# A change to a kernel

A Trainium2 kernel in Tile. Each change is traced through the code before it is run; then its result is given, and at the end why.

## The reference

~~~python
import numpy as np
import jax
import jax.numpy as jnp
def _softmax(x, axis=-1):
    return jax.nn.softmax(x, axis=axis)
def _gelu(x):
    return jax.nn.gelu(x, approximate=True)
def _silu(x):
    return jax.nn.silu(x)
def _sigmoid(x):
    return jax.nn.sigmoid(x)
def _layernorm(x, axis=-1, eps=1e-05):
    m = jnp.mean(x, axis=axis, keepdims=True)
    v = jnp.var(x, axis=axis, keepdims=True)
    return (x - m) / jnp.sqrt(v + eps)
def _scatter_add(tgt, idx, src, axis=0):
    return tgt.at[idx].add(src)
def _segment_sum(src, seg, n):
    return jax.ops.segment_sum(src, seg, n)
kernel_name = 'mk_adaln_d1_jaxref_r8_9aa6c8'
def setup_inputs(seed: int=0):
    np.random.seed(seed)
    _w = jnp.asarray
    def _L0_attn_setup():
        import jax, jax.numpy as jnp
        from jax import lax
        import numpy as np
        D_MODEL = 256
        D_INNER = 256
        D_STATE = 64
        NH = 32
        HEADDIM = D_INNER // NH
        D_CONV = 4
        CONV_DIM = D_INNER + 2 * NH * D_STATE
        IN_DIM = 2 * D_INNER + 2 * NH * D_STATE + NH
        B_SZ, L_SEQ = (2, 128)
        def segsum(a):
            T = a.shape[-1]
            strict = jnp.tril(jnp.ones((T, T), bool), -1)
            X = jnp.where(strict, a[..., :, None], 0.0)
            S = jnp.cumsum(X, axis=-2)
            keep = jnp.tril(jnp.ones((T, T), bool))
            return jnp.where(keep, S, -jnp.inf)
        key = jax.random.key(seed)
        ks = jax.random.split(key, 5)
        s = 0.02
        return {'u': jax.random.normal(ks[0], (B_SZ, L_SEQ, D_MODEL), jnp.float32), 'W_in': jax.random.normal(ks[1], (IN_DIM, D_MODEL), jnp.float32) * s, 'conv_w': jax.random.normal(ks[2], (CONV_DIM, 1, D_CONV), jnp.float32) * 0.2, 'conv_b': jnp.zeros((CONV_DIM,), jnp.float32), 'z_bias': jnp.zeros((D_INNER,), jnp.float32), 'D': jnp.ones((NH,), jnp.float32), 'W_out': jax.random.normal(ks[3], (D_MODEL, D_INNER), jnp.float32) * s}
    _L0_attn_in = _L0_attn_setup()
    def _L0_ffn_setup():
        import jax, jax.numpy as jnp
        import numpy as np
        B, S, D, H = (4, 256, 256, 1024)
        def fwht(x):
            orig_shape = x.shape
            n = orig_shape[-1]
            x = x.reshape(-1, n)
            h = 1
            while h < n:
                xb = x.reshape(-1, n // (2 * h), 2, h)
                a = xb[:, :, 0, :]
                b = xb[:, :, 1, :]
                x = jnp.stack([a + b, a - b], axis=2).reshape(-1, n)
                h *= 2
            scale = jnp.asarray(1.0 / np.sqrt(n), dtype=x.dtype)
            return (x * scale).reshape(orig_shape)
        key = jax.random.key(seed)
        kx, k1, k2, k3 = jax.random.split(key, 4)
        x = jax.random.normal(kx, (B, S, D), dtype=jnp.float32)
        W1 = jax.random.normal(k1, (H, D), dtype=jnp.float32) * (1.0 / np.sqrt(D))
        W2 = jax.random.normal(k2, (D, H), dtype=jnp.float32) * (1.0 / np.sqrt(H))
        W3 = jax.random.normal(k3, (H, D), dtype=jnp.float32) * (1.0 / np.sqrt(D))
        return {'x': x, 'W1': W1, 'W2': W2, 'W3': W3}
    _L0_ffn_in = _L0_ffn_setup()
    _L0_c = _w((lambda *s: np.random.randn(*s).astype(np.float32) * 0.05)(4, 256))
    _L0_wmod = _w((lambda *s: np.random.randn(*s).astype(np.float32) * 0.05)(256, 6 * 256) * 256 ** (-0.5))
    _d = {'L0_attn_u': _L0_attn_in['u'], 'L0_attn_W_in': _L0_attn_in['W_in'], 'L0_attn_conv_w': _L0_attn_in['conv_w'], 'L0_attn_conv_b': _L0_attn_in['conv_b'], 'L0_attn_z_bias': _L0_attn_in['z_bias'], 'L0_attn_D': _L0_attn_in['D'], 'L0_attn_W_out': _L0_attn_in['W_out'], 'L0_ffn_W1': _L0_ffn_in['W1'], 'L0_ffn_W2': _L0_ffn_in['W2'], 'L0_ffn_W3': _L0_ffn_in['W3'], 'L0_c': _L0_c, 'L0_wmod': _L0_wmod}
    _x0 = _d['L0_attn_u']
    _d['L0_attn_u'] = jax.random.normal(jax.random.fold_in(jax.random.key(seed), 1), (4, 512, 256), dtype=_x0.dtype)
    del _x0
    return _d
def reference(L0_attn_u, L0_attn_W_in, L0_attn_conv_w, L0_attn_conv_b, L0_attn_z_bias, L0_attn_D, L0_attn_W_out, L0_ffn_W1, L0_ffn_W2, L0_ffn_W3, L0_c, L0_wmod):
    def _L0_attn_ref(u, W_in, conv_w, conv_b, z_bias, D, W_out):
        import jax, jax.numpy as jnp
        from jax import lax
        import numpy as np
        D_MODEL = 256
        D_INNER = 256
        D_STATE = 64
        NH = 32
        HEADDIM = D_INNER // NH
        D_CONV = 4
        CONV_DIM = D_INNER + 2 * NH * D_STATE
        IN_DIM = 2 * D_INNER + 2 * NH * D_STATE + NH
        B_SZ, L_SEQ = (2, 128)
        def segsum(a):
            T = a.shape[-1]
            strict = jnp.tril(jnp.ones((T, T), bool), -1)
            X = jnp.where(strict, a[..., :, None], 0.0)
            S = jnp.cumsum(X, axis=-2)
            keep = jnp.tril(jnp.ones((T, T), bool))
            return jnp.where(keep, S, -jnp.inf)
        b, l, _ = u.shape
        proj = u @ W_in.T
        xBC, z, A_log = jnp.split(proj, [CONV_DIM, CONV_DIM + D_INNER], axis=-1)
        xc = lax.conv_general_dilated(xBC.transpose(0, 2, 1), conv_w, (1,), [(D_CONV - 1, 0)], feature_group_count=CONV_DIM)
        xBC = (xc + conv_b[None, :, None]).transpose(0, 2, 1)
        x, Bm, Cm = jnp.split(xBC, [D_INNER, D_INNER + NH * D_STATE], axis=-1)
        x = x.reshape(b, l, NH, HEADDIM)
        Bm = Bm.reshape(b, l, NH, D_STATE)
        Cm = Cm.reshape(b, l, NH, D_STATE)
        a = -jax.nn.softplus(A_log).transpose(0, 2, 1)
        Lm = jnp.exp(segsum(a))
        M = jnp.einsum('blhn,bshn,bhls->bhls', Cm, Bm, Lm)
        y = jnp.einsum('bhls,bshp->blhp', M, x)
        y = y + D[None, None, :, None] * x
        y = y.reshape(b, l, D_INNER)
        out = y * jax.nn.silu(z + z_bias) @ W_out.T
        return out
    def _L0_ffn_ref(x, W1, W2, W3):
        import jax, jax.numpy as jnp
        import numpy as np
        B, S, D, H = (4, 256, 256, 1024)
        def fwht(x):
            orig_shape = x.shape
            n = orig_shape[-1]
            x = x.reshape(-1, n)
            h = 1
            while h < n:
                xb = x.reshape(-1, n // (2 * h), 2, h)
                a = xb[:, :, 0, :]
                b = xb[:, :, 1, :]
                x = jnp.stack([a + b, a - b], axis=2).reshape(-1, n)
                h *= 2
            scale = jnp.asarray(1.0 / np.sqrt(n), dtype=x.dtype)
            return (x * scale).reshape(orig_shape)
        up_gate = jnp.einsum('bsd,hd->bsh', x, W1)
        up_lin = jnp.einsum('bsd,hd->bsh', x, W3)
        hidden = jax.nn.silu(up_gate) * up_lin
        hidden = fwht(hidden)
        out = jnp.einsum('bsh,dh->bsd', hidden, W2)
        return out
    x = L0_attn_u
    mod = (_silu(L0_c) @ L0_wmod).reshape(L0_c.shape[0], 6, 1, -1)
    sa, ca, ga, sb, cb, gb = (mod[:, 0], mod[:, 1], mod[:, 2], mod[:, 3], mod[:, 4], mod[:, 5])
    ga = (2 * (ga >= 0) - 1) * jnp.maximum(jnp.abs(ga), 0.25)
    gb = (2 * (gb >= 0) - 1) * jnp.maximum(jnp.abs(gb), 0.25)
    h = _layernorm(x, axis=-1) * (1 + ca) + sa
    x = x + ga * _L0_attn_ref(h, L0_attn_W_in, L0_attn_conv_w, L0_attn_conv_b, L0_attn_z_bias, L0_attn_D, L0_attn_W_out)
    h = _layernorm(x, axis=-1) * (1 + cb) + sb
    x = x + gb * _L0_ffn_ref(h, L0_ffn_W1, L0_ffn_W2, L0_ffn_W3)
    return x
_drawn_inputs = setup_inputs
def setup_inputs(seed=0):
    import zlib
    import numpy as np
    out = dict(_drawn_inputs(seed))
    spreads = {'L0_attn_conv_b': (0.0, 0.1), 'L0_attn_z_bias': (0.0, 0.1), 'L0_attn_D': (1.0, 0.2)}
    factors = {}
    for name, (base, spread) in spreads.items():
        noise = np.random.default_rng([zlib.crc32(name.encode()), seed]).standard_normal(out[name].shape)
        drawn = base * np.exp(spread * noise) if base else spread * noise
        out[name] = jnp.asarray(drawn.astype(out[name].dtype))
    for name, factor in factors.items():
        out[name] = (out[name] * factor).astype(out[name].dtype)
    return out
~~~

## The kernel

This version passes the check below.

~~~python
from contextlib import ExitStack
import ml_dtypes
import numpy as np
import concourse.bacc as bacc
import concourse.bass as bass
import concourse.tile as tile
from concourse import mybir
from concourse.bass_utils import run_bass_kernel_spmd
F32 = mybir.dt.float32
F32R = mybir.dt.float32r
BF16 = mybir.dt.bfloat16
AF = mybir.ActivationFunctionType
ALU = mybir.AluOpType
PSUM = bass.MemoryType.PSUM
DRAM = bass.MemoryType.DRAM
NB, S, DM = 4, 512, 256
NH, HD = 32, 8
Q = 64
NC = S // Q
HF = 1024
EPS = 1e-5
BF = ml_dtypes.bfloat16
def mamba_ffn(tc, ctx, u, c_t, wmod, win_t, cw, cb, zb, dsk, wo_t, w13_t, w2_t,
              k_ident, k_reset, k_dl, k_dr, k_had, out):
    nc = tc.nc
    ve, ac, gp, pe = nc.vector, nc.scalar, nc.gpsimd, nc.tensor
    E = ctx.enter_context
    NL = 6
    E(tc.manual_schedule(engines={mybir.EngineType.SP}))
    const = E(tc.tile_pool(name="const", bufs=1))
    wk = E(tc.tile_pool(name="wk", bufs=2))
    dram = E(tc.tile_pool(name="dram", bufs=1, space=DRAM))
    ps_p = E(tc.tile_pool(name="ps_p", bufs=3, space=PSUM))
    ps_m = E(tc.tile_pool(name="ps_m", bufs=3, space=PSUM))
    ps_1 = E(tc.tile_pool(name="ps_1", bufs=1, space=PSUM))
    later, now = {}, [0]
    def after(steps, fn, *args):
        later.setdefault(now[0] + steps, []).append(lambda: fn(*args))
    def tick(k):
        now[0] = k
        for fn in later.pop(k, []):
            fn()
    def cload(src, shape, name, eng=nc.scalar):
        t = const.tile(shape, F32, name=name)
        eng.dma_start(t, src)
        return t
    def work(shape, name, tag, bufs=2, dtype=F32):
        return wk.tile(shape, dtype, name=name, tag=tag, bufs=bufs)
    def mtile(shape, name):
        return ps_m.tile(shape, F32, name=name, tag="m")
    def ptile(name):
        return ps_p.tile([128, S], F32, name=name, tag="p")
    def load_x(which, b, src):
        t = work([128, 4, DM], f"x{which}{b}", "x", 1)
        nc.sync.dma_start(t, src)
        return t
    def tok_rows(ap):
        return ap.rearrange("(t p) d -> p t d", p=128)
    x_in = {0: load_x(0, 0, tok_rows(u[0]))}
    c_sb = cload(c_t.rearrange("(k p) b -> p k b", p=128), [128, 2, NB], "c_sb")
    ident = cload(k_ident, [128, 128], "ident")
    msc = const.tile([128, 8, NB], F32, name="msc")
    gdr = dram.tile([NB, 2, DM], F32, name="gdr")
    th = const.tile([128, 2, NB], F32, name="th")
    ac.activation(th, c_sb, AF.Tanh, scale=0.5)
    sc = const.tile([128, 2, NB], F32, name="sc")
    ve.scalar_tensor_tensor(sc, th, 1.0, c_sb, ALU.add, ALU.mult)
    ve.tensor_scalar(sc, sc, 0.5, None, ALU.mult)
    def load_mod(grp, eng, *tag):
        t = wms[grp] = work([128, 2, DM], f"wm{grp}", *tag)
        eng.dma_start(t, wmod[:, DM * grp : DM * grp + DM].rearrange("(k p) c -> p k c", p=128))
        return t
    wms = {}
    for grp in (0, 1):
        load_mod(grp, nc.scalar, "bt", 6)
    def modulation(which):
        pm = mtile([128, 4, NB], f"pm{which}")
        for w in range(2):
            wm = wms[3 * which + w]
            for k in range(2):
                for kk in range(2):
                    pe.matmul(pm[:, 2 * w + k], wm[:, kk, 128 * k : 128 * k + 128], sc[:, kk],
                              start=(kk == 0), stop=(kk == 1))
        ve.tensor_copy(msc[:, 4 * which : 4 * which + 2], pm[:, 0:2])
        ve.tensor_scalar(msc[:, 4 * which + 2 : 4 * which + 4], pm[:, 2:4], 1.0, None, ALU.add)
    def gates():
        pg = mtile([128, 512], "pg")
        for n, grp in enumerate((2, 5)):
            wm = wms[grp]
            for kk in range(2):
                pe.matmul(pg[:NB, 256 * n : 256 * n + 256], sc[:, kk], wm[:, kk],
                          start=(kk == 0), stop=(kk == 1))
        gr = work([NB, 512], "gr", "l", NL)
        sg = work([NB, 512], "sg", "l", NL)
        ve.tensor_scalar(sg, pg[:NB], 0.0, 2.0, ALU.is_ge, ALU.mult)
        ac.activation(gr, pg[:NB], AF.Abs)
        ve.tensor_scalar(gr, gr, 0.25, None, ALU.max)
        ve.scalar_tensor_tensor(gr, sg, -1.0, gr, ALU.add, ALU.mult)
        after(2, nc.sync.dma_start, gdr, gr.rearrange("b (n d) -> b n d", n=2))
    modulation(0)
    def load_gate(which, b):
        t = work([128, DM], f"gate{which}{b}", "gate")
        nc.sync.dma_start(t, bass.AP(gdr.tensor, gdr.offset + (2 * b + which) * DM, [[0, 128], [1, DM]]))
        return t
    reset = cload(k_reset, [128, 128], "reset")
    cw_sb = cload(cw, [128, 34, 4], "cw_sb")
    cb_sb = cload(cb, [128, 34], "cb_sb")
    zb_sb = cload(zb, [128, 2], "zb_sb")
    d_sb = cload(dsk, [128, 2], "d_sb")
    hzb = const.tile([128, 2], F32, name="hzb")
    gp.tensor_scalar(hzb, zb_sb, 0.5, None, ALU.mult)
    neghalf = const.tile([128, 4], F32, name="neghalf")
    gp.memset(neghalf, -0.5)
    xpad = const.tile([128, 2, NC, 4, 32], F32, name="xpad")
    sts = [const.tile([128, NC - 1, 4, 32], F32, name=f"sts{pp}") for pp in range(2)]
    xwz = const.tile([128, 4, 4, 2, 2, 16], F32, name="xwz")
    for t in [xpad, xwz] + sts:
        gp.memset(t, 0.0)
    dls = [const.tile([94, 8, 128], BF16, name=f"dl{n}") for n in range(2)]
    drs = [const.tile([94, 4, S], BF16, name=f"dr{n}") for n in range(2)]
    for t in dls:
        nc.scalar.dma_start(t, k_dl.unsqueeze(1).to_broadcast([94, 8, 128]))
    for t in drs:
        nc.scalar.dma_start(t, k_dr.unsqueeze(1).to_broadcast([94, 4, S]))
    def fetch(src, c0, width, name, tag="stage", bufs=3):
        ts = []
        for k in range(2):
            t = work([128, width], f"{name}{k}_{c0}", tag, bufs)
            nc.sync.dma_start(t, src[128 * k : 128 * k + 128, c0 : c0 + width])
            ts.append(t)
        return ts
    def split(dst, c0, width, ts):
        for k, t in enumerate(ts):
            d = dst[:, :, k, c0 : c0 + width]
            ve.tensor_copy(d[:, 0], t)
            gp.tensor_tensor(d[:, 1], t, d[:, 0].bitcast(F32), ALU.subtract)
    wa = const.tile([128, 2, 32], F32, name="wa")
    nc.sync.dma_start(wa, win_t[:, 512:544].rearrange("(k p) c -> p k c", p=128))
    wxz = {}
    wo = const.tile([128, 2, 2, DM], F32R, name="wo")
    wq = {}
    def fetch_quad(n, half, **kw):
        return fetch(win_t[:, 544 + 1024 * n : 544 + 1024 * n + 1024], 512 * half, 512, f"wq{n}", **kw)
    def split_quad(n, half, ts):
        if half == 0:
            wq[n] = work([128, 2, 2, 1024], f"wq{n}", "wq", 2, F32R)
        split(wq[n], 512 * half, 512, ts)
    def load_quad(n, half):
        split_quad(n, half, fetch_quad(n, half))
    def fetch_xz(i, **kw):
        return fetch(win_t[:, 256 * i : 256 * i + 256], 0, 256, f"wxz{i}", **kw)
    def split_xz(i, ts):
        wxz[i] = work([128, 2, 2, 256], f"wxz{i}", "wxz", 1, F32R)
        split(wxz[i], 0, 256, ts)
    def load_wo():
        for k in range(2):
            st = work([128, 512], f"wo{k}", "stage", 3)
            nc.sync.dma_start(st[:, :DM], wo_t[128 * k : 128 * k + 128])
            ve.tensor_scalar(st[:, :DM], st[:, :DM], 0.5, None, ALU.mult)
            ve.tensor_copy(wo[:, 0, k], st[:, :DM])
            gp.tensor_tensor(wo[:, 1, k], st[:, :DM], wo[:, 0, k].bitcast(F32), ALU.subtract)
    w2d = dram.tile([128, 8, 2, DM], F32, name="w2d")
    had = cload(k_had, [128, 128], "had")
    w2s = {}
    def prepare_w2(cc):
        src, dst = [work([128, 8, 64], f"w2{v}{cc}", "stage", 3) for v in "ab"]
        nc.sync.dma_start(src, w2_t[cc])
        for h in (1, 2, 4):
            v = "p (x two h) d -> p two x h d"
            s_, d_ = src.rearrange(v, two=2, h=h), dst.rearrange(v, two=2, h=h)
            ve.tensor_tensor(d_[:, 0], s_[:, 0], s_[:, 1], ALU.add)
            gp.tensor_tensor(d_[:, 1], s_[:, 0], s_[:, 1], ALU.subtract)
            src, dst = dst, src
        w2s[cc] = src
    def finish_w2(cc):
        src = w2s.pop(cc)
        ph = mtile([128, 8, 64], f"hd{cc}")
        pe.matmul(ph, had, src, start=True, stop=True)
        hi, lo = [work([128, 8, 64], f"w2{v}{cc}", "stage", 3, F32R) for v in ("hi", "lo")]
        ac.activation(hi, ph, AF.Copy)
        ve.tensor_tensor(lo, ph, hi.bitcast(F32), ALU.subtract)
        for v, t in enumerate((hi, lo)):
            after(1, nc.sync.dma_start, w2d[:, :, v, 64 * cc : 64 * cc + 64], t.bitcast(F32))
    PASSES = ((0, 0), (0, 1), (1, 0))
    def proj(ps, w, c0, ht):
        n = 0
        for k in range(2):
            for a, b in PASSES:
                pe.matmul(ps, w[:, a, k, c0 : c0 + 128], ht[k][:, b], start=(n == 0), stop=(n == 5))
                n += 1
    def normalize(b, which, x):
        mv = work([128, 4, 2], f"mv{which}{b}", "mv")
        rs = work([128, 4], f"rs{which}{b}", "rs")
        xn = work([128, 4, DM], f"xn{which}{b}", "xn", 1)
        for t in range(4):
            bs = work([128, 6], f"bs{which}{b}{t}", "bs")
            ve.bn_stats(bs, x[:, t])
            ve.bn_aggr(mv[:, t], bs)
        ve.tensor_scalar(rs, mv[:, :, 1], EPS, None, ALU.add)
        gp.tensor_tensor(rs, rs, neghalf, ALU.pow)
        for t in range(4):
            ve.tensor_scalar(xn[:, t], x[:, t], mv[:, t, 0:1], rs[:, t : t + 1], ALU.subtract, ALU.mult)
        return xn
    def modulate(b, which, xn):
        full, hts = [], []
        for k in range(2):
            pt = mtile([128, S], f"pt{which}{b}{k}")
            for t in range(4):
                pe.transpose(pt[:, 128 * t : 128 * t + 128], xn[:, t, 128 * k : 128 * k + 128], ident)
            sh = msc[:, 4 * which + k, b : b + 1]
            scl = msc[:, 4 * which + 2 + k, b : b + 1]
            f = work([128, S], f"hf{which}{b}{k}", "hf")
            ht = work([128, 2, S], f"ht{which}{b}{k}", "ht", 6, F32R)
            ac.activation(ht[:, 0], pt, AF.Identity, bias=sh, scale=scl)
            ve.tensor_scalar(f, pt, scl, sh, ALU.mult, ALU.add)
            ve.tensor_tensor(ht[:, 1], f, ht[:, 0].bitcast(F32), ALU.subtract)
            full.append(f)
            hts.append(ht)
        return full, hts
    def spill(name, tiles):
        d = dram.tile([128, 2, 2, S], F32, name=name)
        for k in range(2):
            after(2, nc.sync.dma_start, d[:, k], tiles[k].bitcast(F32))
        return d
    def refill(name, d):
        ts = []
        for k in range(2):
            t = work([128, 2, S], f"{name}{k}", "ht", 6, F32R)
            gp.dma_start(t, d[:, k])
            ts.append(t)
        return ts
    ht, htd, h2d, x2d, ygd = {}, {}, {}, {}, {}
    wdec, p_dr, p_dr3, p_end = {}, {}, {}, {}
    xns, fulls, phss, dfs = {}, {}, {}, {}
    def prologue(b, part):
        if part == 0:
            if b not in x_in:
                x_in[b] = load_x(0, b, tok_rows(u[b]))
            xns[b] = normalize(b, 0, x_in.pop(b))
        elif part == 1:
            fulls[b], ht[0, b] = modulate(b, 0, xns.pop(b))
            htd[b] = spill(f"htd{b}", ht[0, b])
        elif part == 2:
            full = fulls.pop(b)
            pa = mtile([128, 128], f"pa{b}")
            for k in range(2):
                for t in range(4):
                    pe.matmul(pa[32 * t : 32 * t + 32], wa[:, k], full[k][:, 128 * t : 128 * t + 128],
                              start=(k == 0), stop=(k == 1), skip_group_check=True, tile_position=(0, 32 * t))
            e = work([128, 128], f"spe{b}", "spe", 1)
            at = work([128, 128], f"at{b}", "at", 1)
            ac.activation(e, pa, AF.Abs)
            ve.tensor_scalar(at, pa, 0.0, -1.0, ALU.max, ALU.mult)
            ac.activation(e, e, AF.Exp, scale=-1.0)
            ac.activation(e, e, AF.Ln, bias=1.0)
            ve.tensor_tensor(at, at, e, ALU.subtract)
            phs = phss[b] = work([128, 128], f"phs{b}", "phs", 1)
            ve.tensor_tensor_scan(phs, reset, at, 0.0, ALU.mult, ALU.add)
            parts = work([128, 3, 128], f"parts{b}", "parts", 1, BF16)
            rest = work([128, 128], f"rest{b}", "at", 1)
            ve.tensor_copy(parts[:, 0], phs)
            ve.tensor_tensor(rest, phs, parts[:, 0], ALU.subtract)
            ve.tensor_copy(parts[:, 1], rest)
            ve.tensor_tensor(parts[:, 2], rest, parts[:, 1], ALU.subtract)
            p_dr3[b] = dram.tile([NH, 3, S], BF16, name=f"p3{b}")
            p_dr[b] = dram.tile([NH, S], F32, name=f"pd{b}")
            p_end[b] = dram.tile([NH, NC], F32, name=f"pend{b}")
            for t in range(4):
                nc.sync.dma_start(p_dr3[b][:, :, 128 * t : 128 * t + 128], parts[32 * t : 32 * t + 32])
            after(1, write_sums, b, phs)
        elif part == 3:
            phs = phss.pop(b)
            df = dfs[b] = work([128, 128], f"df{b}", "df", 1)
            p_c = phs.rearrange("p (c l) -> p c l", l=Q)
            ve.tensor_tensor(df.rearrange("p (c l) -> p c l", l=Q), p_c[:, :, Q - 1 :].to_broadcast([128, 2, Q]),
                             p_c, ALU.subtract)
            ac.activation(df, df, AF.Exp)
        else:
            pw = mtile([128, 128], f"pw{b}")
            pe.transpose(pw, dfs.pop(b), ident)
            wdec[b] = const.tile([128, 4, NH], F32, name=f"wd{b}")
            ac.activation(wdec[b].rearrange("p t h -> p (t h)"), pw, AF.Copy)
    def write_sums(b, phs):
        for t in range(4):
            nc.sync.dma_start(p_dr[b][:, 128 * t : 128 * t + 128], phs[32 * t : 32 * t + 32])
            nc.sync.dma_start(p_end[b][:, 2 * t : 2 * t + 2], phs[32 * t : 32 * t + 32, Q - 1 :: Q])
    def conv(ps, tl, dst):
        w = cw_sb[:, tl]
        ac.activation(dst, ps, AF.Identity, bias=cb_sb[:, tl : tl + 1], scale=w[:, 3:4])
        v = work([128, S], "cv", "cv", 3)
        ac.activation(v, ps, AF.Copy, scale=w[:, 0:1])
        ve.scalar_tensor_tensor(dst[:, 1:], ps[:, : S - 1], w[:, 2:3], dst[:, 1:], ALU.mult, ALU.add)
        ve.scalar_tensor_tensor(dst[:, 2:], ps[:, : S - 2], w[:, 1:2], dst[:, 2:], ALU.mult, ALU.add)
        gp.tensor_tensor(dst[:, 3:], dst[:, 3:], v[:, : S - 3], ALU.add)
    units = [(i, b) for i in range(2) for b in range(NB)]
    NP = 64
    def where(k):
        i, b = units[k // 8]
        return i, b, (k // 4) % 2, k % 4
    lts, bcs, ccs, bts, exs, xcs, xds, dcs, stt, pys, zts = {}, {}, {}, {}, {}, {}, {}, {}, {}, {}, {}
    def load_d(m):
        n, pp = divmod(m, 2)
        i, b = units[n]
        t = p_dr3[b]
        if pp == 0:
            for part in range(3):
                src = bass.AP(t.tensor, t.offset + (16 * i * 3 + part) * S, [[Q, NC], [3 * S, 16], [1, Q]])
                nc.sync.dma_start(dls[n % 2][64 + 8 * part : 72 + 8 * part], src)
        src = bass.AP(t.tensor, t.offset + (16 * i + 2 * pp) * 3 * S, [[S, 6], [12 * S, 4], [1, S]])
        nc.sync.dma_start(drs[pp][88:94], src)
    def prep_l(k):
        i, b, pp, g = where(k)
        pl = mtile([128, S], f"pl{k}")
        pe.matmul(pl, dls[k // 8 % 2][:, 2 * g + pp], drs[pp][:, g], start=True, stop=True)
        lts[k] = work([128, S], f"l{k}", "l", NL)
        ac.activation(lts[k], pl, AF.Exp)
    def project(k):
        i, b, pp, g = where(k)
        w = wq[2 * i + pp]
        tl = 2 + 8 * (2 * i + pp) + 2 * g
        for half, (dct, nm, nb) in enumerate(((bcs, "bc", 3), (ccs, "cc", 8))):
            pb = ptile(f"p{nm}{k}")
            proj(pb, w, 256 * g + 128 * half, ht[i, b])
            dct[k] = work([128, S], f"{nm}{k}", nm, nb)
            conv(pb, tl + half, dct[k])
    def attend(k):
        bc, cc, lt = bcs.pop(k), ccs[k], lts[k]
        pg = mtile([128, S], f"pG{k}")
        for c in range(NC):
            for j in range(2):
                r, l = slice(64 * j, 64 * j + 64), slice(Q * c, Q * c + Q)
                pe.matmul(pg[r, l], bc[r, l], cc[r, l], start=True, stop=True)
        ve.tensor_tensor(lt, pg, lt, ALU.mult)
        pt = mtile([128, 4, 128], f"bT{k}")
        for t in range(4):
            pe.transpose(pt[:, t], bc[:, 128 * t : 128 * t + 128], ident)
        bts[k] = work([128, 4, 128], f"bt{k}", "bt", 6)
        ac.activation(bts[k], pt, AF.Copy)
    def x_part1(n):
        i, b = units[n]
        ex = work([128, S], f"ex{n}", "ex")
        nc.sync.dma_start(ex, bass.AP(p_dr[b].tensor, p_dr[b].offset + 16 * i * S, [[S, 16], [0, 8], [1, S]]))
        ac.activation(ex, ex, AF.Exp)
        exs[n] = ex
        de = work([128, 16, NC], f"de{n}", "de", 1)
        for pp in range(2):
            nc.sync.dma_start(de[:, 8 * pp : 8 * pp + 8].rearrange("p (g j) c -> p g (j c)", j=2),
                              bass.AP(p_end[b].tensor, p_end[b].offset + (16 * i + 2 * pp) * NC,
                                      [[0, 128], [4 * NC, 4], [1, 2 * NC]]))
        ac.activation(de, de, AF.Exp)
        ve.memset(de[:, :, 0:1], 0.0)
        dc = dcs[n] = work([128, 16, HD, NC], f"dc{n}", "dc", 1)
        ac.activation(dc, de.unsqueeze(2).to_broadcast([128, 16, HD, NC]), AF.Copy)
        px = ptile(f"px{n}")
        proj(px, wxz[i], 0, ht[i, b])
        xcs[n] = work([128, S], f"xc{n}", "xc")
        conv(px, i, xcs[n])
    def x_part2(n):
        xds[n] = []
        for hf in range(2):
            xd = work([128, 4, 2, Q], f"xd{n}{hf}", "xd", 2)
            xch = xcs[n][:, 256 * hf : 256 * hf + 256].rearrange("p (c l) -> p c l", l=Q)
            ac.activation(xd, xch.unsqueeze(2).to_broadcast([128, 4, 2, Q]), AF.Copy)
            xds[n].append(xd)
    def x_part3(n):
        i, b = units[n]
        for hf, xd in enumerate(xds.pop(n)):
            pt = mtile([128, 4, 128], f"xt{n}{hf}")
            for c in range(4):
                pe.transpose(pt[:, c], xd[:, c].rearrange("p r l -> p (r l)"), ident)
            for pp in range(2):
                for j in range(2):
                    o = 8 * (2 * pp + j)
                    src = pt[64 * j : 64 * j + 64].rearrange("p c (g x) -> p c g x", g=4)[:, :, :, o : o + 8]
                    ve.tensor_copy(xpad[64 * j : 64 * j + 64, pp, 4 * hf : 4 * hf + 4, :, o : o + 8], src)
            for q in range(2):
                sl = slice(64 * q, 64 * q + 64)
                for t in range(2):
                    tt = 2 * hf + t
                    src = pt[sl, 2 * t + q].rearrange("p (a h x) -> p a h x", h=2, x=8)
                    dst = xwz[sl, tt, :, :, q].rearrange("p g a (h x) -> p (g a) h x", x=8)
                    wv = wdec[b][sl, tt, 16 * i : 16 * i + 16].rearrange("p (a h) -> p a h", h=2)
                    ve.tensor_tensor(dst, src, wv.unsqueeze(3).to_broadcast([64, 8, 2, 8]), ALU.mult)
    def states(m):
        pp = m % 2
        pst = mtile([128, 4, 128], f"ps{m}")
        for t in range(4):
            for g in range(4):
                pe.matmul(pst[32 * g : 32 * g + 32, t], xwz[:, t, g, pp].rearrange("p q x -> p (q x)"),
                          bts[4 * m + g][:, t], start=True, stop=True, tile_position=(0, 32 * g))
        for g in range(4):
            bts.pop(4 * m + g)
        stt[m] = work([128, 4, 128], f"st{m}", "st", 1)
        ac.activation(stt[m], pst, AF.Copy)
    def intra(m):
        n, pp = divmod(m, 2)
        if pp == 0:
            pys[n] = (ps_1.tile([128, S], F32, name=f"py{n}", tag="y"),
                      ps_1.tile([128, S], F32, name=f"pi{n}", tag="yi"))
        py = pys[n][0]
        for c in range(NC):
            for g in range(4):
                l = slice(Q * c, Q * c + Q)
                pe.matmul(py[32 * g : 32 * g + 32, l], xpad[:, pp, c, g], lts[4 * m + g][:, l],
                          start=(pp == 0 and c == 0), stop=(pp == 1), skip_group_check=True,
                          tile_position=(0, 32 * g))
        for g in range(4):
            lts.pop(4 * m + g)
    def turn_states(m):
        n, pp = divmod(m, 2)
        st = stt.pop(m)
        pt = mtile([128, 4, 16, NC], f"sT{m}")
        for t in range(4):
            pe.transpose(pt[:, :, :, 2 * t : 2 * t + 2].rearrange("p g x q -> p g q x"), st[:, t], ident)
        sn = work([128, 4, 16, NC], f"sn{m}", "xd", 2)
        ve.tensor_tensor_scan(sn.rearrange("p g x c -> p (g x c)"),
                              dcs[n][:, 8 * pp : 8 * pp + 8].rearrange("p h x c -> p (h x c)"),
                              pt.rearrange("p g x c -> p (g x c)"), 0.0, ALU.mult, ALU.add)
        for j in range(2):
            o, sl = 8 * (2 * pp + j), slice(64 * j, 64 * j + 64)
            ac.activation(sts[pp][sl, :, :, o : o + 8].rearrange("p c g x -> p g x c"),
                          sn[sl, :, 8 * j : 8 * j + 8, : NC - 1], AF.Copy)
    def inter(m):
        n, pp = divmod(m, 2)
        pi = pys[n][1]
        for c in range(1, NC):
            for g in range(4):
                l = slice(Q * c, Q * c + Q)
                pe.matmul(pi[32 * g : 32 * g + 32, l], sts[pp][:, c - 1, g], ccs[4 * m + g][:, l],
                          start=(pp == 0 and c == 1), stop=(pp == 1), skip_group_check=True,
                          tile_position=(0, 32 * g))
        for g in range(4):
            ccs.pop(4 * m + g)
    def gate_z(n):
        i, b = units[n]
        pz = ptile(f"pz{n}")
        proj(pz, wxz[i], 128, ht[i, b])
        zt = work([128, S], f"zt{n}", "zt", 1)
        zz = work([128, S], f"zz{n}", "zz", 1)
        ac.activation(zt, pz, AF.Tanh, bias=hzb[:, i : i + 1], scale=0.5)
        ac.activation(zz, pz, AF.Identity, bias=zb_sb[:, i : i + 1])
        ve.scalar_tensor_tensor(zt, zt, 1.0, zz, ALU.add, ALU.mult)
        zts[n] = zt
    def gate_y(n):
        i, b = units[n]
        ex, xc, zt = exs.pop(n), xcs.pop(n), zts.pop(n)
        py, pi = pys.pop(n)
        ve.tensor_tensor(ex[:, Q:], ex[:, Q:], pi[:, Q:], ALU.mult)
        ve.scalar_tensor_tensor(xc, xc, d_sb[:, i : i + 1], py, ALU.mult, ALU.add)
        gp.tensor_tensor(xc[:, Q:], xc[:, Q:], ex[:, Q:], ALU.add)
        gp.tensor_tensor(xc, xc, zt, ALU.mult)
        yg = work([128, 2, S], f"yg{n}", "yg", 1, F32R)
        ac.activation(yg[:, 0], xc, AF.Copy)
        gp.tensor_tensor(yg[:, 1], xc, yg[:, 0].bitcast(F32), ALU.subtract)
        return yg
    def out_project(b, ygs, ga, x):
        for t2 in range(2):
            po = mtile([128, 2, DM], f"po{b}{t2}")
            for t in range(2):
                tok = slice(128 * (2 * t2 + t), 128 * (2 * t2 + t) + 128)
                m = 0
                for k in range(2):
                    for a, w_ in PASSES:
                        pe.matmul(po[:, t], ygs[k][:, a, tok], wo[:, w_, k], start=(m == 0), stop=(m == 5))
                        m += 1
            tmp = work([128, 2, DM], f"ot{b}{t2}", "ot", 1)
            ve.tensor_tensor(tmp, po, ga.unsqueeze(1).to_broadcast([128, 2, DM]), ALU.mult)
            gp.tensor_tensor(x[:, 2 * t2 : 2 * t2 + 2], x[:, 2 * t2 : 2 * t2 + 2], tmp, ALU.add)
    ygt, gat = {}, {}
    def finish_unit(n, part):
        i, b = units[n]
        if part == 0:
            if i == 1:
                x_in[b] = load_x(1, b, tok_rows(u[b]))
                gat[b] = load_gate(0, b)
                ygt[0, b] = work([128, 2, S], f"yr{b}", "yr", 1, F32R)
                gp.dma_start(ygt[0, b], ygd[b])
            ygt[i, b] = gate_y(n)
            if i == 0:
                ygd[b] = dram.tile([128, 2, S], F32, name=f"ygd{b}")
                after(2, nc.sync.dma_start, ygd[b], ygt.pop((0, b)).bitcast(F32))
        elif i == 1 and part == 1:
            out_project(b, [ygt.pop((k, b)) for k in range(2)], gat.pop(b), x_in[b])
            x2d[b] = dram.tile([128, 4, DM], F32, name=f"x2d{b}")
            after(1, nc.sync.dma_start, x2d[b], x_in[b])
        elif i == 1 and part == 2:
            xns[b] = normalize(b, 1, x_in.pop(b))
        elif i == 1 and part == 3:
            _, h2 = modulate(b, 1, xns.pop(b))
            h2d[b] = spill(f"h2d{b}", h2)
    LOOK_P = 2
    def step(k):
        tick(k)
        m, r = divmod(k, 4)
        if r == 0 and m >= 1:
            states(m - 1)
            intra(m - 1)
        if k < NP:
            attend(k)
        if r == 1 and m >= 1:
            turn_states(m - 1)
        if r == 2 and m >= 1:
            inter(m - 1)
        n, r8 = divmod(k, 8)
        if k + 1 < NP:
            project(k + 1)
        if r == 2 and m + 1 < 16:
            load_d(m + 1)
        if k + LOOK_P < NP:
            prep_l(k + LOOK_P)
        if n < 8:
            if r8 == 1:
                x_part1(n)
            if r8 == 2:
                x_part2(n)
            if r8 == 3:
                x_part3(n)
            if r8 == 6:
                gate_z(n)
        if n >= 1 and r8 in (2, 3, 4, 5):
            finish_unit(n - 1, r8 - 2)
        if n + 1 < 8:
            i, b = units[n + 1]
            if r8 < 5 and i == 0:
                prologue(b, r8)
            if r8 == 4 and i == 1:
                ht[i, b] = refill(f"hr{b}", htd[b])
        if k == 1:
            split_quad(1, 0, q10)
        if k == 2:
            split_quad(1, 1, q11)
        if k in (27, 28, 31, 32):
            load_quad(*{27: (2, 0), 28: (2, 1), 31: (3, 0), 32: (3, 1)}[k])
        if k == 31:
            split_xz(1, fetch_xz(1))
        if k == 15:
            load_wo()
        if k in (17, 20):
            for grp in ((3, 4) if k == 17 else (2, 5)):
                load_mod(grp, nc.sync, "stage", 3)
        if k == 19:
            modulation(1)
        if k == 22:
            gates()
        if 36 <= k < 56 and k % 5 == 0:
            prepare_w2((k - 40) // 5)
        if 36 <= k < 60 and k % 5 == 3 and k > 38:
            finish_w2((k - 43) // 5)
        if k == 59:
            load_ffn(0, 0)
        if k == 61:
            load_ffn(0, 512)
        if k == 63:
            load_ffn(1, 0, 512)
    wf = {}
    def load_ffn(h, *c0s):
        if 0 in c0s:
            wf[h] = work([128, 2, 2, 1024], f"wf{h}", "wq", 2, F32R)
        for c0 in c0s:
            split(wf[h], c0, 512, fetch(w13_t[:, 1024 * h : 1024 * h + 1024], c0, 512, f"wf{h}"))
    early = dict(tag="cc", bufs=8)
    prologue(0, 0)
    q00 = fetch_quad(0, 0, **early)
    fxz = fetch_xz(0, **early)
    q01 = fetch_quad(0, 1, **early)
    q10 = fetch_quad(1, 0, **early)
    q11 = fetch_quad(1, 1)
    split_quad(0, 0, q00)
    prologue(0, 1)
    prologue(0, 2)
    load_d(0)
    project(0)
    prologue(0, 3)
    prologue(0, 4)
    split_xz(0, fxz)
    for k in range(LOOK_P):
        prep_l(k)
    split_quad(0, 1, q01)
    for k in range(NP):
        step(k)
    h2 = {0: refill("h20", h2d[0])}
    w2h = []
    def ffn_up(b, f):
        w = wf[f // 4]
        p1, p3 = ptile(f"f1{b}{f}"), ptile(f"f3{b}{f}")
        proj(p1, w, 256 * (f % 4), h2[b])
        proj(p3, w, 256 * (f % 4) + 128, h2[b])
        t = work([128, S], f"ft{b}{f}", "bt", 6)
        ac.activation(t, p1, AF.Tanh, scale=0.5)
        ve.scalar_tensor_tensor(t, t, 1.0, p1, ALU.add, ALU.mult)
        ve.tensor_tensor(t, t, p3, ALU.mult)
        hi = work([128, S], f"fh{b}{f}", "cc", 8, F32R)
        lo = work([128, S], f"fl{b}{f}", "cc", 8, F32R)
        ac.activation(hi, t, AF.Copy)
        gp.tensor_tensor(lo, t, hi.bitcast(F32), ALU.subtract)
        return hi, lo
    def ffn_down(b, f, hid, pds):
        for t in range(4):
            tok = slice(128 * t, 128 * t + 128)
            for m, (a, w_) in enumerate(PASSES):
                pe.matmul(pds[t // 2][:, t % 2], hid[a][:, tok], w2h[f][:, w_],
                          start=(f == 0 and t % 2 == 0 and m == 0), stop=(f == 7 and m == 2),
                          skip_group_check=True)
    def ffn_out(b, pds, gb, x2):
        for t2 in range(2):
            o = work([128, 2, DM], f"fo{b}{t2}", "ot", 1)
            ve.tensor_tensor(o, pds[t2], gb.unsqueeze(1).to_broadcast([128, 2, DM]), ALU.mult)
            gp.tensor_tensor(x2[:, 2 * t2 : 2 * t2 + 2], x2[:, 2 * t2 : 2 * t2 + 2], o, ALU.add)
            nc.sync.dma_start(out[b, 256 * t2 : 256 * t2 + 256].rearrange("(t p) d -> p t d", p=128),
                              x2[:, 2 * t2 : 2 * t2 + 2])
    LAG = 3
    hid, pds, x2, gb = {}, {}, {}, {}
    for s in range(8 * NB + LAG):
        tick(NP + s)
        if s == 0:
            states(15)
            intra(15)
        if s == 1:
            turn_states(15)
        if s == 2:
            inter(15)
        if s in (2, 3, 4, 5):
            finish_unit(7, s - 2)
        if s == 0:
            for f in range(8):
                t = work([128, 2, DM], f"w2h{f}", *(("l", NL) if f < NL else ("bc", 3)), F32R)
                gp.dma_start(t, w2d[:, f])
                w2h.append(t)
        if s < 8 * NB:
            hid[s] = ffn_up(s // 8, s % 8)
        if s >= LAG:
            b, f = divmod(s - LAG, 8)
            if f == 0:
                pds[b] = [ps_1.tile([128, 2, DM], F32, name=f"pd{v}{b}", tag=v) for v in ("y", "yi")]
            ffn_down(b, f, hid.pop(s - LAG), pds[b])
            if f == 4:
                x2[b], gb[b] = load_x(2, b, x2d[b]), load_gate(1, b)
            if f == 7:
                ffn_out(b, pds.pop(b), gb.pop(b), x2.pop(b))
        if s % 8 == 3 and s // 8 + 1 < NB:
            b = s // 8 + 1
            h2[b] = refill(f"h2{b}", h2d[b])
def _constants():
    p = np.arange(128)
    reset = np.tile((p % Q != 0).astype(np.float32), (128, 1))
    l, c = np.arange(S) % Q, np.arange(S) // Q
    dl = np.zeros((94, 128), BF)
    dl[:64] = np.arange(64)[:, None] == (p % Q)[None, :]
    dr = np.zeros((94, S), BF)
    dr[:64] = np.where(l[None, :] < np.arange(64)[:, None], -1e30, 0.0)
    for part in range(3):
        dr[64 + 8 * part : 72 + 8 * part] = -1.0 * (np.arange(NC)[:, None] == c[None, :])
        for j in range(2):
            dl[88 + 3 * j + part] = p // Q == j
    had = np.array([[1.0]])
    while had.shape[0] < 128:
        had = np.block([[had, had], [had, -had]])
    return dict(k_ident=np.eye(128, dtype=np.float32), k_reset=reset, k_dl=dl, k_dr=dr,
                k_had=(had / 64.0).astype(np.float32))
def kernel(L0_attn_u, L0_attn_W_in, L0_attn_conv_w, L0_attn_conv_b, L0_attn_z_bias, L0_attn_D, L0_attn_W_out,
           L0_ffn_W1, L0_ffn_W2, L0_ffn_W3, L0_c, L0_wmod):
    A = lambda v: np.ascontiguousarray(np.asarray(v))
    w_in = np.asarray(L0_attn_W_in)
    order = []
    for i in range(2):
        for pp in range(2):
            for g in range(4):
                for base in (256, 2304):
                    h = 16 * i + 4 * g + 2 * pp
                    order.append(base + 64 * h + np.arange(128))
    order = np.concatenate(order)
    z = 4352
    rows = np.concatenate([np.arange(128), z + np.arange(128), 128 + np.arange(128), z + 128 + np.arange(128),
                           np.arange(4608, 4640), order])
    crow = np.concatenate([np.arange(256), order])
    chan = lambda v: A(v.reshape(-1, 128).T)
    arrays = dict(
        u=A(L0_attn_u),
        c_t=A(np.asarray(L0_c).T),
        wmod=A(L0_wmod),
        win_t=A(w_in[rows].T),
        cw=A(np.asarray(L0_attn_conv_w)[crow, 0].reshape(34, 128, 4).transpose(1, 0, 2)),
        cb=chan(np.asarray(L0_attn_conv_b)[crow]),
        zb=chan(np.asarray(L0_attn_z_bias)),
        dsk=chan(np.repeat(np.asarray(L0_attn_D), HD)),
        wo_t=A(np.asarray(L0_attn_W_out).T),
        w13_t=A(np.stack([np.asarray(w).reshape(8, 128, DM) for w in (L0_ffn_W1, L0_ffn_W3)], 1).reshape(2 * HF, DM).T),
        w2_t=A(np.asarray(L0_ffn_W2).reshape(4, 64, 8, 128).transpose(0, 3, 2, 1)),
        **_constants(),
    )
    nc = bacc.Bacc("TRN2", target_bir_lowering=False, num_devices=1)
    aps = {n: nc.dram_tensor(n, v.shape, BF16 if v.dtype == BF else F32, kind="ExternalInput").ap() for n, v in arrays.items()}
    out = nc.dram_tensor("out_y", (NB, S, DM), F32, kind="ExternalOutput").ap()
    with tile.TileContext(nc, schedule_with_timeline_sim=True, auto_bufs=True) as tc:
        with ExitStack() as ctx:
            mamba_ffn(tc, ctx, out=out, **aps)
    nc.finalize()
    r = run_bass_kernel_spmd(nc, [arrays], core_ids=[0])
    return r.results[0]["out_y"]
~~~

## The check

Each version is built for the chip and then run in the instruction-level simulator with its race detector on. The run must end, and the outputs must be finite and agree with the reference within bounds. A version can fail by a data race, a semaphore race, a deadlock, NaN or inf, wrong values, a read of memory that it has not written, or a refusal by the build. The simulator fills memory that was never written with NaN and refuses most reads of bytes that still belong to an earlier tile. Tile gives a tile its slot at its first write; tiles of one tag take their slots in the order in which the code first writes them, while other ready work may be reordered; a deadlock over slots is found when the kernel is built. The race detector takes semaphore waits and drains, with what follows from them, as order. Queue order serves between TensorE's matmuls and transposes, except in the row-tile case below; on another engine it does not order a compute instruction's write after an earlier compute instruction's read, whatever the distance. It also counts as data races, when nothing orders them, two engines on one PSUM bank and 32-partition quadrant, reads included; two matmuls from different row tiles of one tiling mode into one bank and quadrant; and two Pool instructions in which different Q7 cores both read or both write the same 16 partitions, the cores being counted from each operand's start partition. A wait on an engine's compute instruction covers its earlier compute instructions. Most reads of SBUF or PSUM bytes last written under another tensor's name are refused, padding included.

## Change 1, to the kernel above

~~~diff
--- before.py
+++ after.py
@@ -50,22 +50,27 @@
         return ps_m.tile(shape, F32, name=name, tag="m")
     def ptile(name):
         return ps_p.tile([128, S], F32, name=name, tag="p")
-    def load_x(which, b, src):
+    def load_x(which, b, src, step=4):
         t = work([128, 4, DM], f"x{which}{b}", "x", 1)
-        nc.sync.dma_start(t, src)
+        for n in range(0, 4, step):
+            nc.sync.dma_start(t[:, n : n + step], src[:, n : n + step])
         return t
     def tok_rows(ap):
         return ap.rearrange("(t p) d -> p t d", p=128)
-    x_in = {0: load_x(0, 0, tok_rows(u[0]))}
+    x_in = {0: load_x(0, 0, tok_rows(u[0]), 1)}
+    neghalf = const.tile([128, 4], F32, name="neghalf")
+    gp.memset(neghalf, -0.5)
+    warm = const.tile([128, 4], F32, name="warm")
+    ac.activation(warm, neghalf, AF.Tanh)
     c_sb = cload(c_t.rearrange("(k p) b -> p k b", p=128), [128, 2, NB], "c_sb")
-    ident = cload(k_ident, [128, 128], "ident")
     msc = const.tile([128, 8, NB], F32, name="msc")
     gdr = dram.tile([NB, 2, DM], F32, name="gdr")
     th = const.tile([128, 2, NB], F32, name="th")
     ac.activation(th, c_sb, AF.Tanh, scale=0.5)
     sc = const.tile([128, 2, NB], F32, name="sc")
-    ve.scalar_tensor_tensor(sc, th, 1.0, c_sb, ALU.add, ALU.mult)
-    ve.tensor_scalar(sc, sc, 0.5, None, ALU.mult)
+    gp.tensor_tensor(sc, th, c_sb, ALU.mult)
+    gp.tensor_tensor(sc, sc, c_sb, ALU.add)
+    gp.tensor_scalar(sc, sc, 0.5, None, ALU.mult)
     def load_mod(grp, eng, *tag):
         t = wms[grp] = work([128, 2, DM], f"wm{grp}", *tag)
         eng.dma_start(t, wmod[:, DM * grp : DM * grp + DM].rearrange("(k p) c -> p k c", p=128))
@@ -73,6 +78,7 @@
     wms = {}
     for grp in (0, 1):
         load_mod(grp, nc.scalar, "bt", 6)
+    ident = cload(k_ident, [128, 128], "ident")
     def modulation(which):
         pm = mtile([128, 4, NB], f"pm{which}")
         for w in range(2):
@@ -108,9 +114,6 @@
     zb_sb = cload(zb, [128, 2], "zb_sb")
     d_sb = cload(dsk, [128, 2], "d_sb")
     hzb = const.tile([128, 2], F32, name="hzb")
-    gp.tensor_scalar(hzb, zb_sb, 0.5, None, ALU.mult)
-    neghalf = const.tile([128, 4], F32, name="neghalf")
-    gp.memset(neghalf, -0.5)
     xpad = const.tile([128, 2, NC, 4, 32], F32, name="xpad")
     sts = [const.tile([128, NC - 1, 4, 32], F32, name=f"sts{pp}") for pp in range(2)]
     xwz = const.tile([128, 4, 4, 2, 2, 16], F32, name="xwz")
@@ -182,12 +185,16 @@
         for v, t in enumerate((hi, lo)):
             after(1, nc.sync.dma_start, w2d[:, :, v, 64 * cc : 64 * cc + 64], t.bitcast(F32))
     PASSES = ((0, 0), (0, 1), (1, 0))
+    TERMS = [(0, 0, 0), (1, 0, 0), (0, 0, 1), (1, 0, 1), (0, 1, 0), (0, 1, 1)]
     def proj(ps, w, c0, ht):
-        n = 0
-        for k in range(2):
-            for a, b in PASSES:
-                pe.matmul(ps, w[:, a, k, c0 : c0 + 128], ht[k][:, b], start=(n == 0), stop=(n == 5))
-                n += 1
+        for n, (a, b, k) in enumerate(TERMS):
+            last[pe] = pe.matmul(ps, w[:, a, k, c0 : c0 + 128], ht[k][:, b], start=(n == 0), stop=(n == 5))
+    last = {}
+    def behind(*engines):
+        stack = ExitStack()
+        for e in engines:
+            stack.enter_context(tc.issue_after(last[e].ins))
+        return stack
     def normalize(b, which, x):
         mv = work([128, 4, 2], f"mv{which}{b}", "mv")
         rs = work([128, 4], f"rs{which}{b}", "rs")
@@ -197,7 +204,7 @@
             ve.bn_stats(bs, x[:, t])
             ve.bn_aggr(mv[:, t], bs)
         ve.tensor_scalar(rs, mv[:, :, 1], EPS, None, ALU.add)
-        gp.tensor_tensor(rs, rs, neghalf, ALU.pow)
+        last[gp] = gp.tensor_tensor(rs, rs, neghalf, ALU.pow)
         for t in range(4):
             ve.tensor_scalar(xn[:, t], x[:, t], mv[:, t, 0:1], rs[:, t : t + 1], ALU.subtract, ALU.mult)
         return xn
@@ -213,7 +220,7 @@
             ht = work([128, 2, S], f"ht{which}{b}{k}", "ht", 6, F32R)
             ac.activation(ht[:, 0], pt, AF.Identity, bias=sh, scale=scl)
             ve.tensor_scalar(f, pt, scl, sh, ALU.mult, ALU.add)
-            ve.tensor_tensor(ht[:, 1], f, ht[:, 0].bitcast(F32), ALU.subtract)
+            last[ve] = ve.tensor_tensor(ht[:, 1], f, ht[:, 0].bitcast(F32), ALU.subtract)
             full.append(f)
             hts.append(ht)
         return full, hts
@@ -245,7 +252,7 @@
             pa = mtile([128, 128], f"pa{b}")
             for k in range(2):
                 for t in range(4):
-                    pe.matmul(pa[32 * t : 32 * t + 32], wa[:, k], full[k][:, 128 * t : 128 * t + 128],
+                    last[pe] = pe.matmul(pa[32 * t : 32 * t + 32], wa[:, k], full[k][:, 128 * t : 128 * t + 128],
                               start=(k == 0), stop=(k == 1), skip_group_check=True, tile_position=(0, 32 * t))
             e = work([128, 128], f"spe{b}", "spe", 1)
             at = work([128, 128], f"at{b}", "at", 1)
@@ -261,7 +268,7 @@
             ve.tensor_copy(parts[:, 0], phs)
             ve.tensor_tensor(rest, phs, parts[:, 0], ALU.subtract)
             ve.tensor_copy(parts[:, 1], rest)
-            ve.tensor_tensor(parts[:, 2], rest, parts[:, 1], ALU.subtract)
+            last[ve] = ve.tensor_tensor(parts[:, 2], rest, parts[:, 1], ALU.subtract)
             p_dr3[b] = dram.tile([NH, 3, S], BF16, name=f"p3{b}")
             p_dr[b] = dram.tile([NH, S], F32, name=f"pd{b}")
             p_end[b] = dram.tile([NH, NC], F32, name=f"pend{b}")
@@ -351,6 +358,8 @@
         ve.memset(de[:, :, 0:1], 0.0)
         dc = dcs[n] = work([128, 16, HD, NC], f"dc{n}", "dc", 1)
         ac.activation(dc, de.unsqueeze(2).to_broadcast([128, 16, HD, NC]), AF.Copy)
+    def x_proj(n):
+        i, b = units[n]
         px = ptile(f"px{n}")
         proj(px, wxz[i], 0, ht[i, b])
         xcs[n] = work([128, S], f"xc{n}", "xc")
@@ -489,6 +498,7 @@
             _, h2 = modulate(b, 1, xns.pop(b))
             h2d[b] = spill(f"h2d{b}", h2)
     LOOK_P = 2
+    AHEAD = 3
     def step(k):
         tick(k)
         m, r = divmod(k, 4)
@@ -502,7 +512,7 @@
         if r == 2 and m >= 1:
             inter(m - 1)
         n, r8 = divmod(k, 8)
-        if k + 1 < NP:
+        if AHEAD <= k + 1 < NP:
             project(k + 1)
         if r == 2 and m + 1 < 16:
             load_d(m + 1)
@@ -511,6 +521,8 @@
         if n < 8:
             if r8 == 1:
                 x_part1(n)
+                if n > 0:
+                    x_proj(n)
             if r8 == 2:
                 x_part2(n)
             if r8 == 3:
@@ -525,6 +537,8 @@
                 prologue(b, r8)
             if r8 == 4 and i == 1:
                 ht[i, b] = refill(f"hr{b}", htd[b])
+        if k == 0:
+            prologue(0, 4)
         if k == 1:
             split_quad(1, 0, q10)
         if k == 2:
@@ -565,17 +579,24 @@
     q01 = fetch_quad(0, 1, **early)
     q10 = fetch_quad(1, 0, **early)
     q11 = fetch_quad(1, 1)
-    split_quad(0, 0, q00)
+    with behind(gp):
+        split_quad(0, 0, q00)
     prologue(0, 1)
+    with behind(gp, ve):
+        gp.tensor_scalar(hzb, zb_sb, 0.5, None, ALU.mult)
+        split_xz(0, fxz)
+        split_quad(0, 1, q01)
     prologue(0, 2)
     load_d(0)
-    project(0)
+    with behind(pe):
+        project(0)
+    for k in range(1, AHEAD):
+        project(k)
+    x_proj(0)
     prologue(0, 3)
-    prologue(0, 4)
-    split_xz(0, fxz)
-    for k in range(LOOK_P):
-        prep_l(k)
-    split_quad(0, 1, q01)
+    with behind(pe):
+        for k in range(LOOK_P):
+            prep_l(k)
     for k in range(NP):
         step(k)
     h2 = {0: refill("h20", h2d[0])}
@@ -605,7 +626,7 @@
         for t2 in range(2):
             o = work([128, 2, DM], f"fo{b}{t2}", "ot", 1)
             ve.tensor_tensor(o, pds[t2], gb.unsqueeze(1).to_broadcast([128, 2, DM]), ALU.mult)
-            gp.tensor_tensor(x2[:, 2 * t2 : 2 * t2 + 2], x2[:, 2 * t2 : 2 * t2 + 2], o, ALU.add)
+            (ve if b == NB - 1 else gp).tensor_tensor(x2[:, 2 * t2 : 2 * t2 + 2], x2[:, 2 * t2 : 2 * t2 + 2], o, ALU.add)
             nc.sync.dma_start(out[b, 256 * t2 : 256 * t2 + 256].rearrange("(t p) d -> p t d", p=128),
                               x2[:, 2 * t2 : 2 * t2 + 2])
     LAG = 3
~~~

### Trace

1. The hunks, in order.
   - `load_x` gains `step`. x00 arrives in four SP DMAs of one row block each; every other call keeps one DMA.
   - `neghalf` and its memset move up. A new `warm` [128,4] const tile gets a Tanh. The `ident` load moves behind wm0 and wm1. `sc` is now made by three Pool instructions.
   - The `hzb` write moves to the prologue code.
   - `proj` loops over `TERMS`. `last` and `behind` are new, and `last[gp]`, `last[ve]`, `last[pe]` are set in `normalize`, `modulate`, `prologue` part 2 and `proj`.
   - `x_proj` is cut out of `x_part1`. `AHEAD = 3` gates `project` in `step`.
   - `prologue(0, 4)` moves to k == 0. The start order changes: both splits come earlier, then project(0..2), `x_proj(0)`, and prep_l.
   - The last batch's final add in `ffn_out` goes to VectorE.

2. `load_x`. With step 1, n = 0, 1, 2, 3 writes `t[:, n : n + 1]`, [128,1,256] each, so all 4 x 256 columns are filled. `bn_stats(bs, x[:, t])` reads a block written under the same tile name. With step 4 the loop runs once, 0:4, also for `x2d[b]`. Complete.

3. `neghalf`, `warm` and `ident`. The memset precedes both readers, the new Tanh and `pow`. `warm` is written and never read, 16 bytes per partition before padding; its growth is too small for a sum. `ident` is first read by the transposes of `modulate`, after its load in the code, and Tile makes the wait.

4. Is `sc` the same value? Before it was (th + 1) * c * 0.5. Now th*c, plus c, times 0.5: equal up to rounding. All operands are SBUF fp32, legal for Pool. Each instruction starts at partition 0, so each core touches its own 16 partitions in all three. The in-place chain is a same-name dependency that Tile tracks.

5. `TERMS` against `PASSES`. As (a,b,k): (0,0,0), (1,0,0), (0,0,1), (1,0,1), (0,1,0), (0,1,1). The old loop gave (0,0), (0,1), (1,0) for k = 0 and 1, the same six. `start=(n == 0)` and `stop=(n == 5)` still mark first and last, and each group fills a `p` bank of its own (512 fp32, 2 KiB). Only summation order moves.

6. Does `last` hold every key when it is read?
   - `behind(gp)` comes after `prologue(0, 0)`, whose `normalize` sets `last[gp]`.
   - `behind(gp, ve)` comes after `prologue(0, 1)`, whose `modulate` sets `last[ve]`.
   - `behind(pe)` around `project(0)` comes after part 2's `pa` matmuls. The second one sees the last matmul of `x_proj(0)`.
   - `last = {}` runs before any call. `behind` enters the contexts and returns the stack, and `with` closes it.
   - The handle's `.ins` is not shown elsewhere in the code; nothing printed contradicts it.

7. Can the order edges form a cycle? Every edge goes from a later-traced instruction to an earlier one on the same engine. A cycle would need an earlier instruction that waits on a later one through a slot.
   - `split_quad(0, 0)`'s Pool subtracts wait behind `pow`, which needs the VectorE statistics and `neghalf`, whose memset is traced earlier.
   - The second block's copies wait behind `modulate`'s last subtract, which needs the `pt` banks, `msc` and `xn`; none of them comes from that block.
   - `project(0)` behind `pa` needs `wa` and `full`. `prep_l(0)` behind `x_proj(0)` is followed in step 2 of the slot orders next. SP is scheduled by hand and none of its DMAs gets an edge from `behind`.

8. Slots of `cc`, 8. The staged tiles fill them: q00 two, fxz two, q01 two, q10 two. cc0 and cc1 need q00's pair, cc2 needs fxz's first. Both are freed by splits traced before project(0). In step 2, cc3 takes fxz's second; cc4 and cc5 take q01's; cc6 and cc7 take q10's, freed by `split_quad(1, 0, q10)` at k = 1. In step 6 `inter(0)` pops cc0..3 before project(7); until then 7 are live. Fits.

9. Slots of `bc`, 3. project(0), (1), (2) fill all three with no attend between. Does the fourth meet a held slot? Steps 0 and 1 fail `AHEAD <= k + 1`, so nothing new is written. Step 2 gives project(3), after attend(0..2). bc3 takes bc0's slot, which step 0 released. At k = 62, project(63) is the last, and each of 0..63 is projected once. `cv` (3) and `p` (3) are released inside each conv.

10. Weights. project(2) has g = 2, columns 512..767 of wq[0]. They come from q01, whose `split_quad(0, 1, q01)` now stands before project(0). project(4) at step 3 reads wq[1], split at k = 1 and 2. `x_proj(0)` reads `wxz[0]`, split in the same early block.

11. `x_proj`. For n = 0 it runs before the steps; for n > 0 beside `x_part1(n)`. It binds `i, b` itself, and `x_part1` keeps its own. `xcs[0]` exists before `x_part2(0)` at k = 2. With 2 `xc` slots, `x_proj(n+1)` comes at 8(n+1)+1 and `gate_y(n)` one step later, so two are live.

12. `prologue(0, 4)` at k = 0 pops `dfs[0]`, written by `prologue(0, 3)`. `wdec[0]` is first read by `x_part3(0)` at k = 3. `df` has one slot and df1 is written at k = 3, so df0 is gone by then. Among the three `m` banks, the order is now pl0, pl1, pG0, bT0, pl2, pw0. Each one's evacuation is a ScalarE or VectorE instruction that needs no later `m` tile, except that pG0 needs lts[0], from pl0 earlier.

13. `hzb` is written before `gate_z(0)` at k = 6 reads it. `tick` offsets: `write_sums` still fires at tick(1), ahead of `x_part1(0)`'s read of `p_dr[0]`.

14. Could a NoSync edge take the place of a needed wait? The held pairs share no bytes: splits against `rs` or `ht[:, 1]`, `hzb` against `rs`, px against pl, pa against the `p` bank. So no data dependency runs between an anchor and a held instruction.

15. `ffn_out` for b = 3: x2 and `o` are SBUF fp32, both start at partition 0, legal for VectorE. The store follows as a tracked reader.

16. No fault was found. The riskiest new access is the third early projection, cc2 in fxz's old slot with weights from q01; `split_xz(0, fxz)` and `split_quad(0, 1, q01)` before it close that. What remains is the unseen handling of nested `issue_after`. The forecast is a pass.

Verdict before the run: it passes the check (chance of passing: 87 in 100).

### Result

The version passed the check.

## Why change 1 passed

A near version produced NaN or inf:

~~~text
NonfiniteError: pd0_245 has 65536 nan elements, 100%
~~~

From that version to this one:

~~~diff
--- before.py
+++ after.py
@@ -359,4 +359,6 @@
         dc = dcs[n] = work([128, 16, HD, NC], f"dc{n}", "dc", 1)
         ac.activation(dc, de.unsqueeze(2).to_broadcast([128, 16, HD, NC]), AF.Copy)
+    def x_proj(n):
+        i, b = units[n]
         px = ptile(f"px{n}")
         proj(px, wxz[i], 0, ht[i, b])
@@ -518,6 +520,8 @@
             prep_l(k + LOOK_P)
         if n < 8:
-            if r8 == 1 and n > 0:
+            if r8 == 1:
                 x_part1(n)
+                if n > 0:
+                    x_proj(n)
             if r8 == 2:
                 x_part2(n)
@@ -589,5 +593,5 @@
     for k in range(1, AHEAD):
         project(k)
-    x_part1(0)
+    x_proj(0)
     prologue(0, 3)
     with behind(pe):
~~~

The easiest place to break is the start of unit 0. `prologue(0, 2)` allocates `p_dr[0]` and `p_end[0]` but only queues their writes with `after(1, write_sums, b, phs)`. With `now[0]` at 0, those DMAs are first traced by `tick(1)`. `x_part1(0)` reads both tiles, so it must be traced later.

This version hoists only `x_proj(0)`, which reads `wxz[0]` and `ht[0, 0]`, both already written. `x_part1(0)` stays under `if r8 == 1:` in `step(1)`, whose first line is `tick(k)`.

The near version called `x_part1(0)` before the loop, so its read of `p_dr[0]` was traced ahead of the write. Tile tracks accesses as traced, so the read had no earlier write to wait for. The message names `pd0_245`, matching `name=f"pd{b}"` with b = 0. Its 65536 elements equal the pattern `[[S, 16], [0, 8], [1, S]]`: 16 x 8 x 512, all NaN.

The deciding rule comes from the check: never-written memory is filled with NaN. `p_end[0]` had the same fault there; the message does not name it.

The trace in hindsight. The forecast was right. Step 13 decided it: `write_sums` "still fires at tick(1), ahead of `x_part1(0)`'s read of `p_dr[0]`". It names only `p_dr[0]`; `p_end[0]` is closed by the same line. Step 11 adds that `x_proj(0)` runs before the steps. Step 16 picked the `cc2` projection as riskiest; the near run points to the DRAM read that step 13 closed in one line. Step 6 left the `.ins` handle and step 16 the nested `issue_after` to unseen builder behaviour; the pass settles both for this build and simulator run. A run on the chip is not run.

To carry over. When work is hoisted out of a step loop that also fires deferred writes, check for every DRAM tile the hoisted code reads that the tick tracing its write comes earlier in program order; split the function if only part of it qualifies.
